# A change to a kernel

A Trainium2 kernel in raw Bass. Each change is traced through the code before it is run; then its result is given, and at the end why.

## The inputs

From the reference program:

~~~python
kernel_name = 'mk_perceiver_d1_seqx_r4_e4efa0'
~~~

The reference program's inputs, by name, type and shape:

~~~text
x: float32 [8, 64, 256]
ctx_1024: float32 [8, 1024, 256]
L0_xattn_Wq: float32 [256, 1024]
L0_xattn_Wkv: float32 [256, 2048]
L0_xattn_Wo: float32 [1024, 256]
L0_xattn_ln1_w: float32 [256]
L0_xattn_ln1_b: float32 [256]
L0_xattn_ln2_w: float32 [256]
L0_xattn_ln2_b: float32 [256]
L0_attn_norm_w: float32 [256]
L0_attn_norm_b: float32 [256]
L0_attn_W_in: float32 [256, 1024]
L0_attn_conv_w: float32 [512, 4]
L0_attn_conv_b: float32 [512]
L0_attn_x_proj_w: float32 [512, 33]
L0_attn_dt_w: float32 [512]
L0_attn_dt_b: float32 [512]
L0_attn_A_log: float32 [512, 16]
L0_attn_D: float32 [512]
L0_attn_W_out: float32 [512, 256]
L0_ffn_combine_weights: float32 [2048, 8]
L0_ffn_top_idx: int32 [512, 8]
L0_ffn_W1: float32 [8, 256, 1024]
L0_ffn_b1: float32 [8, 1024]
L0_ffn_W2: float32 [8, 1024, 256]
L0_ffn_b2: float32 [8, 256]
~~~

## The kernel

This version passes the check below. Parts that the changes do not touch are left out, as marked.

~~~python
from contextlib import ExitStack
import concourse.bass as bass
from concourse import mybir
F32 = mybir.dt.float32
F32R = mybir.dt.float32r
BF16 = mybir.dt.bfloat16
I32 = mybir.dt.int32
ALU = mybir.AluOpType
ACT = mybir.ActivationFunctionType
X = mybir.AxisListType.X
ds = bass.ds
P = 128
EPS = 1e-5
def perceiver_kernel(nc, x, ctx_in, Wq, Wkv, Wo, ln1_w, ln1_b, ln2_w, ln2_b,
                     norm_w, norm_b, W_in, conv_w, conv_b, x_proj_w, dt_w, dt_b, A_log, D_skip, W_out,
                     combine_w, top_idx, W1, b1, W2, b2, out):
    B, L, C = x.shape
    S = ctx_in.shape[1]
# ... lines 19 to 21 left out
    CK = C // P
    SJ = S // P
    T = B * L
    TT = T // P
    BP = P // L
    DI = conv_w.shape[0]
    DT = DI // P
    TAPS = conv_w.shape[1]
    NS = A_log.shape[1]
# ... lines 31 to 38 stand in the diff
    assert HP == MISC and C == 2 * P and P == 2 * L and SJ == 8 and TT * P == T == 512
    top = ExitStack()
    with top:
        def sem(name):
            return top.enter_context(nc.semaphore(name))
        def sb(stack, name, shape, dt=F32):
            return stack.enter_context(nc.sbuf_tensor(name, shape, dt))
        def row(v):
            return v.rearrange("(a d) -> a d", a=1)
        ident = sb(top, "ident", [P, P])
        x1 = sb(top, "x1", [P, TT, C])
        q_t = sb(top, "q_t", [P, HP, T])
        psum = top.enter_context(nc.psum_tensor("psum", [P, 8, 512], F32))
# ... lines 52 to 105 left out
        mam = ExitStack()
        room = q_t[:].rearrange("p h t -> p (h t)")
        used = [0]
        def part(*shape):
            size = 1
            for n in shape:
                size *= n
            view = room[:, used[0]:used[0] + size]
            used[0] += size
            return view.rearrange("p (a b) -> p a b", b=shape[-1])
        win = part(CK, 2 * DI)
        wout = part(DT, C)
        wxp = part(DT, NX)
        convw = part(DT, TAPS)
# ... lines 120 to 142 stand in the diff
        trstd = sb(mam, "trstd", [P, TT])
# ... lines 144 to 184 stand in the diff
            "s_id", "s_pstat", "s_pln", "s_platt", "s_pevac", "s_pq", "s_pqe", "s_pwk", "s_pwke", "s_plo"))
        s_cst, s_cmv, s_cvar, s_crs, s_cnm, s_csh, s_cz, s_cw, s_cn, s_khi, s_klo, s_qcur = (sem(n) for n in (
            "s_cst", "s_cmv", "s_cvar", "s_crs", "s_cnm", "s_csh", "s_cz", "s_cw", "s_cn", "s_khi", "s_klo",
            "s_qcur"))
        s_misc, s_mhi, s_mlo = sem("s_misc"), sem("s_mhi"), sem("s_mlo")
        s_latl, s_latm = sem("s_latl"), sem("s_latm")
        (s_lg, s_mx, s_nb, s_exp, s_expl, s_tA, s_tB, s_tC, s_hA, s_hB, s_hC, s_lA, s_lB, s_lC,
         s_den, s_rd, s_pv, s_y, s_yt, s_yte, s_o, s_oe) = (sem(n) for n in (
             "s_lg", "s_mx", "s_nb", "s_exp", "s_expl", "s_tA", "s_tB", "s_tC", "s_hA", "s_hB", "s_hC",
             "s_lA", "s_lB", "s_lC", "s_den", "s_rd", "s_pv", "s_y", "s_yt", "s_yte", "s_o", "s_oe"))
        s_wo, s_woe = sem("s_wo"), sem("s_woe")
        (m_stat, m_ln, m_xt, m_xte, m_xz, m_xze, m_zz, m_conv, m_xc, m_dbc, m_dhi, m_dlo, m_dt0, m_dtu, m_dta,
         m_dtx, m_sel, m_aneg, m_b, m_bs, m_c, m_dec, m_z0, m_drv, m_scan, m_rd, m_acc, m_y, m_out) = (
# ... lines 198 to 206 stand in the diff
            if hp >= n:
                return b, slot, hp - n
            if isinstance(b, int) and b == 0:
                return None
            return b - 1, 1 - slot, hp - n + HP
        def apart(eng):
            eng.sem_inc(s_apart, 1)
        def misc_count(b, m):
            return MISC * b + m + 1
        def misc_dst(slot, m, hi):
# ... lines 217 to 220 left out
            return (kvt_hi if hi else kvt_lo)[slot][:, k, h * 512:(h + 1) * 512]
        def misc_src(m):
            return MB.rearrange("p (a l) -> p a l", l=L) if m < 4 else MB
        def all_steps(loops, body, drain):
            body(0, 0, True, None)
            with loops.Fori(0, B // 2 - 1) as p:
                body(2 * p + 1, 1, True, None)
# ... lines 228 to 233 stand in the diff
            sp.dma_start(x_lat[:], x.rearrange("b l c -> l b c")).then_inc(ld_xlat, 16)
            sp.dma_start(ctx_nat[:], ctx_in[0].rearrange("(p j) c -> p j c", j=SJ)).then_inc(ld_ctx, 16)
            for i, v in enumerate((ln2_w, ln2_b)):
                sp.dma_start(ln2wb[:, i, :], row(v).to_broadcast((L, C))).then_inc(ld_vec2, 16)
            wkv = Wkv.rearrange("(k p) n -> p k n", p=P)
            sp.dma_start(wk_nat[:], wkv[:, :, 0:INNER]).then_inc(ld_wk, 16)
            for i, v in enumerate((ln1_w, ln1_b)):
                sp.dma_start(ln1wb[:, i, :], row(v).to_broadcast((P, C))).then_inc(ld_vec, 16)
            sp.dma_start(wq_sb[:], Wq.rearrange("(k p) n -> p k n", p=P)).then_inc(ld_wq, 16)
            sp.dma_start(wv[:], wkv[:, :, INNER:2 * INNER]).then_inc(ld_wvo, 16)
            sp.dma_start(wo[:], Wo.rearrange("(h p) n -> p h n", p=P)).then_inc(ld_wvo, 16)
            sp.dma_start(x1[:], x.rearrange("(t b) l c -> (b l) t c", b=BP)).then_inc(ld_wvo, 16)
            with sp.Fori(1, B) as b:
                sp.wait_ge(s_misc, MISC * b)
                sp.wait_ge(s_klo, b)
                sp.dma_start(ctx_nat[:], ctx_in[ds(b, 1)].rearrange("a (p j) c -> p (a j) c", j=SJ))\
                    .then_inc(ld_ctx, 16)
            sp.wait_ge(s_qcur, B)
            sp.dma_start(win[:], W_in.rearrange("(k p) n -> p k n", p=P)).then_inc(ld_mam, 16)
            sp.dma_start(wout[:], W_out.rearrange("(k p) n -> p k n", p=P)).then_inc(ld_mam, 16)
            sp.dma_start(wxp[:], x_proj_w.rearrange("(k p) n -> p k n", p=P)).then_inc(ld_mam, 16)
            sp.dma_start(convw[:], conv_w.rearrange("(k p) n -> p k n", p=P)).then_inc(ld_mam, 16)
            with nc.allow_non_contiguous_dma(reason="four short vectors"):
                for i, v in enumerate((conv_b, dt_w, dt_b, D_skip)):
                    sp.dma_start(dvec[:, i, :], v.rearrange("(k p) -> p k", p=P)).then_inc(ld_mam, 16)
# ... lines 259 to 281 stand in the diff
            done = [0]
            def link(ins):
                done[0] += 1
                ins.then_inc(s_pool, 1)
                pool.wait_ge(s_pool, done[0])
            link(pool.memset(ident[:], 0.0))
            pool.affine_select(out=ident[:], in_=ident[:], compare_op=ALU.not_equal, fill=1.0, base=0,
                               pattern=[[-1, P]], channel_multiplier=1).then_inc(s_id, 1)
# ... lines 290 to 300 left out
            def context(b, slot):
# ... lines 302 to 314 left out
                shape = (P, SJ // 2, C)
# ... lines 316 to 331 left out
            pool.tensor_tensor(lat_lo[:], x_lat[:], lat_hi[:].bitcast(F32), ALU.subtract).then_inc(s_plat, 1)
# ... lines 333 to 338 left out
            pool.wait_ge(s_woe, B // 2)
            link(pool.memset(thalf[:], -0.5))
            link(pool.memset(xpad[:], 0.0))
            pool.tensor_scalar(ident_r[:], ident[0:NX, 0:NX], 1.0, 0.0, ALU.mult, ALU.add).then_inc(m_sel, 1)
            pool.wait_ge(m_stat, 1)
            pool.tensor_scalar(tvar[:], tmv[:, :, 1], 1.0, EPS, ALU.mult, ALU.add)
# ... lines 345 to 365 stand in the diff
        @block.vector
        def _(dve):
            done = [0]
            def link(ins):
                done[0] += 1
                ins.then_inc(s_dve, 1)
                dve.wait_ge(s_dve, done[0])
# ... lines 373 to 472 left out
            def drain(b, slot, pair):
                step(b, slot, 0, False, False, pair)
                for hp in (1, 2, 3):
                    p3 = back(b, slot, hp, 3)
                    if p3[0] is not b:
                        dve.wait_ge(s_yt, count(p3[0], p3[2]))
                        dve.tensor_copy(y_t[:], OC[:, 0:C].rearrange("p (k m) -> p k m", k=CK)).then_inc(s_yte, 1)
                    if hp == 3:
                        dve.wait_ge(s_wo, pair + 1)
                        dve.tensor_tensor(x1[:, ds(pair, 1), :], x1[:, ds(pair, 1), :], MB[:, 0:C].unsqueeze(1),
# ... lines 483 to 490 stand in the diff
                    last = dve.tensor_scalar(dst[:, t, :], x1[:, t, :], tmv[:, t, 0:1], rstd[:, t:t + 1],
                                             ALU.subtract, ALU.mult)
            link(last)
            dve.wait_ge(ld_mam, 16 * 11)
            link(dve.tensor_tensor(xn[:], xn[:], nwb[:, 0:1, :].to_broadcast((P, TT, C)), ALU.mult))
            dve.tensor_tensor(xn[:], xn[:], nwb[:, 1:2, :].to_broadcast((P, TT, C)), ALU.add).then_inc(m_ln, 1)
            dve.wait_ge(m_xt, 1)
            link(dve.tensor_copy(xn_t[:], LG))
            dve.sem_inc(m_xte, 1)
            for d in range(DT):
                dve.wait_ge(m_xze, d + 1)
                o = conv[:, d, :].rearrange("p (b l) -> p b l", l=L)
                link(dve.tensor_scalar(o, xpad[:, d, :, 0:L], convw[:, d, 0:1], dvec[:, 0, d:d + 1],
                                       ALU.mult, ALU.add))
                for k in range(1, TAPS):
                    ins = dve.scalar_tensor_tensor(out=o, in0=xpad[:, d, :, k:k + L], scalar=convw[:, d, k:k + 1],
                                                   in1=o, op0=ALU.mult, op1=ALU.add)
# ... lines 508 to 519 stand in the diff
            dve.tensor_tensor(dtx[:], dts[:], xc[:], ALU.mult).then_inc(m_dtx, 1)
            for n in range(NS):
                i = n % 2
                dve.wait_ge(m_z0, n + 1)
                dve.wait_ge(m_drv, n + 1)
                flat = "p a b -> p (a b)"
                dve.tensor_tensor_scan(state[i][:].rearrange(flat), dec[i][:].rearrange(flat),
                                       drive[i][:].rearrange(flat), 0.0, ALU.mult, ALU.add).then_inc(m_scan, 1)
                dve.wait_ge(m_scan, n + 1)
# ... lines 529 to 533 left out
            dve.wait_ge(m_acc, NS)
# ... lines 535 to 537 left out
            dve.tensor_tensor(conv[:], conv[:], zs[:], ALU.mult).then_inc(m_y, 1)
            for t in range(TT):
                dve.wait_ge(m_y, 2 + t)
                link(dve.tensor_tensor(mres[:, t, :], mres[:, t, :], psum[:, 4 + t, 0:C], ALU.add))
                dve.tensor_tensor(x1[:, t, :], x1[:, t, :], mres[:, t, :], ALU.add).then_inc(m_out, 1)
            dve.wait_ge(m_out, TT)
            stats(x1, fstat, fmv, TT).then_inc(f_stat, 1)
            dve.wait_ge(f_rs, 1)
# ... lines 546 to 587 stand in the diff
                act.wait_ge(s_pwk, g + 1)
                act.activation(wk_t[:, 2 * g:2 * g + 2, :], TP[g % 2].rearrange("p (a c) -> p a c", c=C), ACT.Copy)\
                    .then_inc(s_pwke, 1)
            act.wait_ge(s_pevac, 1)
            act.activation(latt_hi[:], LG, ACT.Copy).then_inc(s_pevac, 1)
            for t in range(HP):
                act.wait_ge(s_pq, t + 1)
                act.activation(q_t[:, t, :], psum[:, 4 + t % 2, :], ACT.Copy).then_inc(s_pqe, 1)
            act.wait_ge(s_pqe, HP)
            act.activation(q_cur[:], q_t[:, :, 0:L], ACT.Copy).then_inc(s_qcur, 1)
# ... lines 598 to 602 left out
            def tail_hi(part, now):
                b, slot, hp = now
                u = hp % 2
                turned, high, where, t0, t1 = {"A": (s_tA, s_hA, TP[0], 0, 4), "B": (s_tB, s_hB, TP[1], 4, 8),
# ... lines 607 to 612 left out
            def mean_value(now):
# ... lines 614 to 616 left out
                before = back(b, slot, hp, 1)
# ... lines 618 to 626 left out
            def step(b, slot, hp, live, more, pair):
# ... lines 628 to 635 left out
                if live:
                    act.wait_ge(s_nb, count(b, hp))
                    act.activation(prob[:], LG.rearrange("p a n -> p (a n)"), ACT.Exp,
                                   bias=nbias[slot][:, hp:hp + 1], scale=SCALE,
# ... lines 640 to 642 left out
                    act.activation(prob_lat[hp % 2][:], LAT[:, hp * L:(hp + 1) * L], ACT.Exp,
                                   bias=nbias[slot][:, hp:hp + 1], scale=SCALE,
# ... lines 645 to 661 left out
            act.wait_ge(ld_mam, 16 * 11)
            act.activation(a_neg[:], a_neg[:], ACT.Exp).then_inc(m_aneg, 1)
            act.wait_ge(m_aneg, 1)
            act.activation(a_neg[:], a_neg[:], ACT.Copy, scale=-1.0).then_inc(m_aneg, 1)
            act.wait_ge(m_ln, 1)
            for t in range(2 * DT):
                act.wait_ge(m_xz, t + 1)
                if t < DT:
                    act.activation(xpad[:, t, :, TAPS - 1:], psum[:, t % 2, :].rearrange("p (b l) -> p b l", l=L),
# ... lines 671 to 676 stand in the diff
            act.wait_ge(m_dbc, 1)
            act.activation(dbc_hi[:], psum[0:NX, 2, :], ACT.Copy).then_inc(m_dhi, 1)
            for d in range(DT):
                act.wait_ge(m_dtu, d + 1)
                act.activation(read[0][:, d, :], state[0][:, d, :], ACT.Abs).then_inc(s_act, 1)
            for d in range(DT):
                act.wait_ge(s_act, d + 1)
                act.activation(read[0][:, d, :], read[0][:, d, :], ACT.Exp, scale=-1.0).then_inc(s_act, 1)
            for d in range(DT):
                act.wait_ge(s_act, DT + d + 1)
                act.activation(read[1][:, d, :], read[0][:, d, :], ACT.Ln, bias=1.0).then_inc(m_dta, 1)
            act.wait_ge(m_dtx, 1)
            for n in range(NS):
# ... lines 690 to 693 left out
                act.activation(bmat[i][:], psum[:, 4 + 3 * i, :], ACT.Copy).then_inc(m_bs, 1)
                if n >= 2:
                    act.wait_ge(m_scan, n - 1)
# ... lines 697 to 710 stand in the diff
            pe.wait_ge(ld_wk, 16)
            for g in range(HP // 2):
                if g >= 2:
                    pe.wait_ge(s_pwke, g - 1)
                for a in range(2):
                    for k in range(CK):
                        last = pe.transpose(TP[g % 2][:, (2 * a + k) * P:(2 * a + k + 1) * P],
                                            wk_nat[:, k, (2 * g + a) * P:(2 * g + a + 1) * P], ident[:])
# ... lines 719 to 778 left out
            def turn(now, part):
# ... lines 780 to 786 left out
                before = back(b, slot, hp, 1)
# ... lines 788 to 794 left out
            def times_rows(now):
# ... lines 796 to 799 left out
                before = back(b, slot, hp, 1)
# ... lines 801 to 811 left out
            def turn_value(now):
                b, slot, hp = now
                pe.wait_ge(s_y, count(b, hp))
                before = back(b, slot, hp, 1)
# ... lines 816 to 876 left out
            for k in range(CK):
                for t in range(TT):
                    last = pe.transpose(psum[:, k, t * P:(t + 1) * P], xn[:, t, k * P:(k + 1) * P], ident[:])
            last.then_inc(m_xt, 1)
            pe.wait_ge(m_xte, 1)
            for t in range(2 * DT):
                if t >= 2:
                    pe.wait_ge(m_xze, t - 1)
                for k in range(CK):
# ... lines 886 to 895 stand in the diff
                same = ident_r[:, r:r + 1].to_broadcast((NX, P))
                pe.matmul(where, same, dbc_hi[:], start=True, stop=False)
                return pe.matmul(where, same, dbc_lo[:], start=False, stop=True)
            spread(psum[:, 3, :], 0).then_inc(m_dt0, 1)
            pe.wait_ge(m_xze, 2 * DT)
            pe.wait_ge(m_dtx, 1)
            def spread_in(n):
                if n >= 2:
                    pe.wait_ge(m_bs, n - 1)
                spread(psum[:, 4 + 3 * (n % 2), :], 1 + n).then_inc(m_b, 1)
            def spread_out(n):
# ... lines 907 to 912 stand in the diff
            for n in range(NS):
                if n + 2 < NS:
                    spread_in(n + 2)
                pe.wait_ge(m_rd, n + 1)
                for d in range(DT):
                    last = pe.matmul(psum[:, d, :], ident[:], read[n % 2][:, d, :], start=(n == 0),
                                     stop=(n == NS - 1))
# ... lines 920 to 979 stand in the diff
        'L0_attn_W_out', 'L0_ffn_combine_weights', 'L0_ffn_top_idx', 'L0_ffn_W1', 'L0_ffn_b1', 'L0_ffn_W2',
        'L0_ffn_b2']
_OUTS = [((8, 64, 256), 'float32')]
def kernel(**inputs):
# ... lines 984 to 989 left out
    for name in _INS:
        a = _np.ascontiguousarray(inputs[name])
        arrays[f"in_{name}_dram"] = a
        args.append(nc.dram_tensor(f"in_{name}_dram", a.shape, _mybir.dt.from_np(a.dtype), kind="ExternalInput").ap())
    for i, (shape, dtype) in enumerate(_OUTS):
        dt = _mybir.dt.from_np(_np.dtype(dtype))
        args.append(nc.dram_tensor(f"out_{i}_dram", shape, dt, kind="ExternalOutput").ap())
# ... lines 997 to 1000 left out
~~~

## The check

Each version is built for the chip and then run in the instruction-level simulator with its race detector on. The run must end, and the outputs must be finite and agree with the reference within bounds. A version can fail by a data race, a semaphore race, a deadlock, NaN or inf, wrong values, a read of memory that it has not written, or a refusal by the build. The simulator fills memory that was never written with NaN and refuses most reads of bytes that still belong to an earlier tile.

## Change 1, to the kernel above

~~~diff
--- before.py
+++ after.py
@@ -31,8 +31,10 @@
     NX = x_proj_w.shape[1]
     E, _, FF = W1.shape
     FT = FF // P
-    SLOTS = top_idx.shape[0]
-    SC = SLOTS // P
+    SC = top_idx.shape[0] // P
+    RING = 4
+    EG = E // RING
+    ROUNDS = T // P
     SCALE = float(DH) ** -0.5
     GT = 4
     MISC = 8
@@ -120,23 +122,32 @@
         dvec = part(4, DT)
         a_neg = part(DT, NS)
         nwb = part(2, C)
+        idx_rows = part(3, SC * E)
+        pick = sb(mam, "pick", [P, TT, E, P], F32R)
+        w1, w2 = [sb(mam, "w1_0", [P, CK, FF])], [sb(mam, "w2_0", [P, FT, C])]
+        onehot = sb(mam, "onehot", [P, SC * E, P], BF16)
+        onetile = sb(mam, "onetile", [P, SC * E, TT], BF16)
+        place_f = sb(mam, "place_f", [P, SC * E])
+        tile_f = sb(mam, "tile_f", [P, SC * E])
+        iota_i = sb(mam, "iota_i", [P, P], I32)
+        iota_f = sb(mam, "iota_f", [P, P])
+        before = sb(mam, "before", [P, P], BF16)
+        ones = sb(mam, "ones", [P, P], BF16)
+        valid = sb(mam, "valid", [P, TT, E], BF16)
+        slot_of = sb(mam, "slot_of", [P, TT, E])
+        most = sb(mam, "most", [P, 1])
+        most_i = sb(mam, "most_i", [P, 1], I32)
+        comb = sb(mam, "comb", [P, TT, E])
+        coef = sb(mam, "coef", [P, TT, E])
+        coef_hl = sb(mam, "coef_hl", [P, TT, E, 2], F32R)
+        b1_rows = sb(mam, "b1_rows", [E * FT, P])
+        b1_t = sb(mam, "b1_t", [P, E * FT])
         mres = sb(mam, "mres", [P, TT, C])
-        xn = sb(mam, "xn", [P, TT, C])
-        xn_t = sb(mam, "xn_t", [P, CK, T])
-        xpad = sb(mam, "xpad", [P, DT, B, L + TAPS - 1])
         conv = sb(mam, "conv", [P, DT, T])
-        xc = sb(mam, "xc", [P, DT, T])
-        zs = sb(mam, "zs", [P, DT, T])
-        dts = sb(mam, "dts", [P, DT, T])
-        dtx = sb(mam, "dtx", [P, DT, T])
         ident_r = sb(mam, "ident_r", [NX, NX], F32R)
         dbc_hi = sb(mam, "dbc_hi", [NX, T], F32R)
         dbc_lo = sb(mam, "dbc_lo", [NX, T], F32R)
         bmat = [sb(mam, f"bmat{i}", [P, T]) for i in range(2)]
-        dec = [sb(mam, f"dec{i}", [P, DT, T]) for i in range(2)]
-        drive = [sb(mam, f"drive{i}", [P, DT, T]) for i in range(2)]
-        state = [sb(mam, f"state{i}", [P, DT, T]) for i in range(2)]
-        read = [sb(mam, f"read{i}", [P, DT, T]) for i in range(2)]
         tstat = sb(mam, "tstat", [P, TT, 6])
         tmv = sb(mam, "tmv", [P, TT, 2])
         tvar = sb(mam, "tvar", [P, TT])
@@ -144,41 +155,58 @@
         tvar2 = sb(mam, "tvar2", [P, TT])
         trstd2 = sb(mam, "trstd2", [P, TT])
         thalf = sb(mam, "thalf", [P, TT])
+        front = ExitStack()
+        xn = sb(front, "xn", [P, TT, C])
+        xn_t = sb(front, "xn_t", [P, CK, T])
+        xpad = sb(front, "xpad", [P, DT, B, L + TAPS - 1])
+        front.close()
+        w1.append(sb(mam, "w1_1", [P, CK, FF]))
+        w2.append(sb(mam, "w2_1", [P, FT, C]))
+        sb(mam, "rest_of_front", [P, DT * B * (L + TAPS - 1) + TT * C + CK * T - CK * FF - FT * C])
+        steps = ExitStack()
+        dec = [sb(steps, f"dec{i}", [P, DT, T]) for i in range(2)]
+        drive = [sb(steps, f"drive{i}", [P, DT, T]) for i in range(2)]
+        steps.close()
+        for i in (2, 3):
+            w1.append(sb(mam, f"w1_{i}", [P, CK, FF]))
+            w2.append(sb(mam, f"w2_{i}", [P, FT, C]))
+        res = ExitStack()
+        read = [sb(res, f"read{i}", [P, DT, T]) for i in range(2)]
+        state = [sb(res, f"state{i}", [P, DT, T]) for i in range(2)]
+        res.close()
+        pick_t = sb(mam, "pick_t", [P, E, T], F32R)
+        xg_t = sb(mam, "xg_t", [P, CK, E, P])
+        hid = sb(mam, "hid", [P, FT, P])
+        acc_t = sb(mam, "acc_t", [P, CK, T])
+        oper = ExitStack()
+        dts = sb(oper, "dts", [P, DT, T])
+        dtx = sb(oper, "dtx", [P, DT, T])
+        xc = sb(oper, "xc", [P, DT, T])
+        zs = sb(oper, "zs", [P, DT, T])
+        oper.close()
+        coef_t = sb(mam, "coef_t", [E, T])
+        b2_sb = sb(mam, "b2_sb", [E, C])
+        coef_slot = sb(mam, "coef_slot", [P, E])
+        o_s = sb(mam, "o_s", [P, C])
+        o_hi = sb(mam, "o_hi", [P, C], F32R)
+        o_lo = sb(mam, "o_lo", [P, C], F32R)
+        f_nat = sb(mam, "f_nat", [P, TT, C])
+        f_hi = sb(mam, "f_hi", [P, TT, C], F32R)
+        f_lo = sb(mam, "f_lo", [P, TT, C], F32R)
+        res_nat = sb(mam, "res_nat", [P, TT, C])
+        fstat = sb(mam, "fstat", [P, TT, 6])
+        fmv = sb(mam, "fmv", [P, TT, 2])
+        fvar = sb(mam, "fvar", [P, TT])
+        frstd = sb(mam, "frstd", [P, TT])
+        fhalf = sb(mam, "fhalf", [P, TT])
         mam.close()
-        ffn = ExitStack()
-        w1 = [sb(ffn, f"w1_{i}", [P, CK, FF]) for i in range(2)]
-        w2 = [sb(ffn, f"w2_{i}", [P, FT, C]) for i in range(2)]
-        hid = sb(ffn, "hid", [P, FT, T])
-        f_nat = sb(ffn, "f_nat", [P, TT, C])
-        f_t = sb(ffn, "f_t", [P, CK, T])
-        acc = sb(ffn, "acc", [P, TT, C])
-        b1_rows = sb(ffn, "b1_rows", [E * FT, P])
-        b1_t = sb(ffn, "b1_t", [P, E * FT])
-        b2_sb = sb(ffn, "b2_sb", [E, C])
-        idx_i = sb(ffn, "idx_i", [P, SC, E], I32)
-        idx_f = sb(ffn, "idx_f", [P, SC, E])
-        iota_i = sb(ffn, "iota_i", [P, T], I32)
-        iota_f = sb(ffn, "iota_f", [P, T])
-        onehot = [sb(ffn, f"onehot{i}", [P, SC, T], BF16) for i in range(2)]
-        ones = sb(ffn, "ones", [P, 2], BF16)
-        comb = sb(ffn, "comb", [P, TT, E])
-        coef = sb(ffn, "coef", [P, TT, E])
-        coef_t = sb(ffn, "coef_t", [E, T])
-        fstat = sb(ffn, "fstat", [P, TT, 6])
-        fmv = sb(ffn, "fmv", [P, TT, 2])
-        fvar = sb(ffn, "fvar", [P, TT])
-        frstd = sb(ffn, "frstd", [P, TT])
-        fnm = sb(ffn, "fnm", [P, TT])
-        fshift = sb(ffn, "fshift", [P, TT])
-        fhalf = sb(ffn, "fhalf", [P, TT])
-        ffn.close()
         LG, TP, PV, LAT, OC, MB = psum[:, 0:2, :], [psum[:, 2, :], psum[:, 3, :]], psum[:, 4, 0:C], \
             psum[:, 5, :], psum[:, 6, :], psum[:, 7, :]
         ld_xlat, ld_vec, ld_wq, ld_wk, ld_wvo, ld_ctx = (sem(n) for n in (
             "ld_xlat", "ld_vec", "ld_wq", "ld_wk", "ld_wvo", "ld_ctx"))
         ld_vec2 = sem("ld_vec2")
-        ld_mam, ld_ffn, ld_out = sem("ld_mam"), sem("ld_ffn"), sem("ld_out")
-        ld_e = [sem(f"ld_e{i}") for i in range(2)]
+        ld_mam, ld_idx, ld_comb, ld_b2, ld_out = (sem(n) for n in ("ld_mam", "ld_idx", "ld_comb", "ld_b2", "ld_out"))
+        ld_e = [sem(f"ld_e{i}") for i in range(RING)]
         s_dve, s_pool, s_act, s_pe = sem("s_dve"), sem("s_pool"), sem("s_act"), sem("s_pe")
         s_apart, s_psc, s_plat, m_rs, f_rs = (sem(n) for n in ("s_apart", "s_psc", "s_plat", "m_rs", "f_rs"))
         s_id, s_pstat, s_pln, s_platt, s_pevac, s_pq, s_pqe, s_pwk, s_pwke, s_plo = (sem(n) for n in (
@@ -198,9 +226,11 @@
             sem("m_" + n) for n in (
                 "stat ln xt xte xz xze zz conv xc dbc dhi dlo dt0 dtu dta dtx sel aneg b bs c dec z0 drv scan rd "
                 "acc y out").split())
-        (f_stat, f_ln, f_x, f_xe, f_b1, f_cast, f_iota, f_oh, f_cnt, f_coef, f_ct, f_cte, f_b2, f_h, f_he, f_o,
-         f_oe, f_done) = (sem("f_" + n) for n in (
-             "stat ln x xe b1 cast iota oh cnt coef ct cte b2 h he o oe done").split())
+        r_idx, r_tab, r_oh, r_cnt, r_val, r_pre, r_pos, r_b1, r_b1e = (sem("r_" + n) for n in (
+            "idx tab oh cnt val pre pos b1 b1e").split())
+        (f_stat, f_ln, f_hi_done, f_lo_done, f_hl, f_ct, f_cte, f_pick, f_turn, f_turned, f_cs, f_cse, f_gat, f_gate,
+         f_h, f_he, f_o, f_os, f_oh, f_ol, f_sc, f_sce, f_b2, f_shift, f_all, f_fin, f_done) = (sem("f_" + n) for n in (
+             "stat ln hi lo hl ct cte pick turn turned cs cse gat gate h he o os oh ol sc sce b2 shift all fin done").split())
         def count(b, hp):
             return HP * b + hp + 1
         def back(b, slot, hp, n):
@@ -228,6 +258,12 @@
                 body(2 * p + 2, 0, True, p)
             body(B - 1, 1, False, None)
             drain(B, 0, B // 2 - 1)
+        def further_rounds(eng, do_round):
+            eng.wait_ge(r_pos, 2)
+            longest = eng.value_load(most_i[0:1, 0:1], min_val=0, max_val=T)
+            with eng.If(longest > P):
+                with eng.Fori(1, ROUNDS) as r:
+                    do_round(r)
         block = top.enter_context(nc.Block())
         @block.sync
         def _(sp):
@@ -259,23 +295,35 @@
             sp.dma_start(a_neg[:], A_log.rearrange("(k p) n -> p k n", p=P)).then_inc(ld_mam, 16)
             for i, v in enumerate((norm_w, norm_b)):
                 sp.dma_start(nwb[:, i, :], row(v).to_broadcast((P, C))).then_inc(ld_mam, 16)
-            sp.wait_ge(m_out, TT)
-            sp.dma_start(idx_i[:], top_idx.rearrange("(j p) e -> p j e", p=P)).then_inc(ld_ffn, 16)
-            sp.dma_start(comb[:], combine_w[0:T, :].rearrange("(t p) e -> p t e", p=P)).then_inc(ld_ffn, 16)
-            sp.dma_start(b1_rows[:], b1.rearrange("e (f p) -> (e f) p", p=P)).then_inc(ld_ffn, 16)
-            sp.dma_start(b2_sb[:], b2).then_inc(ld_ffn, 16)
+            with nc.allow_non_contiguous_dma(reason="a short table"):
+                sp.dma_start(idx_rows[:, 0, :].bitcast(I32).rearrange("p (j e) -> p j e", e=E),
+                             top_idx.rearrange("(j p) e -> p j e", p=P)).then_inc(ld_idx, 16)
             def load_expert(e, i):
                 sp.dma_start(w1[i][:], W1[ds(e, 1)].rearrange("a (k p) n -> p (a k) n", p=P)).then_inc(ld_e[i], 16)
                 sp.dma_start(w2[i][:], W2[ds(e, 1)].rearrange("a (k p) n -> p (a k) n", p=P)).then_inc(ld_e[i], 16)
+            sp.wait_ge(s_woe, B // 2)
+            sp.dma_start(comb[:], combine_w[0:T, :].rearrange("(t p) e -> p t e", p=P)).then_inc(ld_comb, 16)
+            sp.dma_start(b1_rows[:], b1.rearrange("e (f p) -> (e f) p", p=P)).then_inc(ld_comb, 16)
             load_expert(0, 0)
+            sp.wait_ge(m_conv, DT)
+            sp.wait_ge(m_xz, 2 * DT)
             load_expert(1, 1)
-            with sp.Fori(1, E // 2) as q:
-                for i in range(2):
-                    sp.wait_ge(f_o, TT * (2 * q - 1 + i))
-                    load_expert(2 * q + i, i)
+            sp.wait_ge(m_scan, NS)
+            load_expert(2, 2)
+            load_expert(3, 3)
+            sp.wait_ge(m_y, 1)
+            sp.dma_start(b2_sb[:], b2).then_inc(ld_b2, 16)
+            for e in range(RING, E):
+                sp.wait_ge(f_o, e - RING + 1)
+                load_expert(e, e % RING)
+            def more_loads(r):
+                for e in range(E):
+                    sp.wait_ge(f_o, E * r + e - RING + 1)
+                    load_expert(e, e % RING)
+            further_rounds(sp, more_loads)
             for t in range(TT):
                 sp.wait_ge(f_done, t + 1)
-                sp.dma_start(out.rearrange("(t b) l c -> t (b l) c", b=BP)[t], acc[:, t, :]).then_inc(ld_out, 16)
+                sp.dma_start(out.rearrange("(t b) l c -> t (b l) c", b=BP)[t], res_nat[:, t, :]).then_inc(ld_out, 16)
             sp.wait_ge(ld_out, 16 * TT)
         @block.gpsimd
         def _(pool):
@@ -345,21 +393,28 @@
             link(pool.tensor_scalar(tvar2[:], tmv[:, :, 1], 1.0 + EPS, EPS * EPS, ALU.mult, ALU.add))
             pool.tensor_tensor(trstd[:], tvar[:], thalf[:], ALU.pow)
             pool.tensor_tensor(trstd2[:], tvar2[:], thalf[:], ALU.pow).then_inc(m_rs, 1)
+            link(pool.memset(ones[:], 1.0))
+            link(pool.affine_select(out=before[:], in_=ones[:], compare_op=ALU.is_ge, fill=0.0, base=0,
+                                    pattern=[[1, P]], channel_multiplier=-1))
+            link(pool.iota(iota_i[:], pattern=[[1, P]], base=0, channel_multiplier=0))
+            link(pool.tensor_copy(iota_f[:], iota_i[:]))
+            pool.sem_inc(r_tab, 1)
+            pool.wait_ge(r_pos, 2)
+            link(pool.tensor_scalar(coef_hl[:, :, :, 0], coef[:], 1.0, 0.0, ALU.mult, ALU.add))
+            pool.tensor_tensor(coef_hl[:, :, :, 1], coef[:], coef_hl[:, :, :, 0].bitcast(F32), ALU.subtract)\
+                .then_inc(f_hl, 1)
             for n in range(NS):
                 i = n % 2
-                pool.wait_ge(m_dec, n + 1)
-                pool.memset(dec[i][:].rearrange("p a (b l) -> p (a b) l", l=L)[:, :, 0:1], 0.0).then_inc(m_z0, 1)
                 pool.wait_ge(m_bs, n + 1)
                 pool.wait_ge(m_dtx, 1)
                 if n >= 2:
                     pool.wait_ge(m_scan, n - 1)
                 pool.tensor_tensor(drive[i][:], dtx[:], bmat[i][:].unsqueeze(1).to_broadcast((P, DT, T)),
                                    ALU.mult).then_inc(m_drv, 1)
+                pool.wait_ge(m_dec, n + 1)
+                pool.memset(dec[i][:].rearrange("p a (b l) -> p (a b) l", l=L)[:, :, 0:1], 0.0).then_inc(m_z0, 1)
             pool.wait_ge(m_out, TT)
             link(pool.memset(fhalf[:], -0.5))
-            link(pool.memset(ones[:], 1.0))
-            link(pool.iota(iota_i[:], pattern=[[1, T]], base=0, channel_multiplier=0))
-            pool.sem_inc(f_iota, 1)
             pool.wait_ge(f_stat, 1)
             link(pool.tensor_scalar(fvar[:], fmv[:, :, 1], 1.0, EPS, ALU.mult, ALU.add))
             pool.tensor_tensor(frstd[:], fvar[:], fhalf[:], ALU.pow).then_inc(f_rs, 1)
@@ -483,8 +538,20 @@
                                           ALU.add).then_inc(s_woe, 1)
             dve.wait_ge(ld_wvo, 48)
             all_steps(dve, body, drain)
+            dve.wait_ge(ld_idx, 16)
+            index = idx_rows[:].bitcast(I32)
+            dve.tensor_scalar(index[:, 1, :], index[:, 0, :], P - 1, None, ALU.bitwise_and)
+            link(dve.tensor_scalar(index[:, 2, :], index[:, 0, :], P.bit_length() - 1, None, ALU.arith_shift_right))
             dve.wait_ge(s_woe, B // 2)
+            dve.tensor_copy(place_f[:], index[:, 1, :])
+            dve.tensor_copy(tile_f[:], index[:, 2, :]).then_inc(r_idx, 1)
             stats(x1, tstat, tmv, TT).then_inc(m_stat, 1)
+            dve.wait_ge(r_tab, 1)
+            dve.wait_ge(r_idx, 1)
+            dve.tensor_tensor(onetile[:], iota_f[:, 0:TT].unsqueeze(1).to_broadcast((P, SC * E, TT)),
+                              tile_f[:].unsqueeze(2).to_broadcast((P, SC * E, TT)), ALU.is_equal)
+            dve.tensor_tensor(onehot[:], iota_f[:].unsqueeze(1).to_broadcast((P, SC * E, P)),
+                              place_f[:].unsqueeze(2).to_broadcast((P, SC * E, P)), ALU.is_equal).then_inc(r_oh, 1)
             dve.wait_ge(m_rs, 1)
             for rstd, dst in ((trstd2, xn), (trstd, mres)):
                 for t in range(TT):
@@ -508,12 +575,37 @@
                     if k < TAPS - 1:
                         link(ins)
                 ins.then_inc(m_conv, 1)
+            dve.wait_ge(r_cnt, 1)
+            counts = psum[:, 7, 0:TT * E].rearrange("p (e t) -> p t e", t=TT)
+            dve.tensor_scalar(valid[:], counts, 1.0, None, ALU.min).then_inc(r_val, 1)
+            dve.wait_ge(ld_comb, 32)
+            dve.tensor_tensor(coef[:], counts, comb[:], ALU.mult).then_inc(r_val, 1)
             dve.wait_ge(m_dhi, 1)
             dve.tensor_tensor(dbc_lo[:], psum[0:NX, 2, :], dbc_hi[:].bitcast(F32), ALU.subtract).then_inc(m_dlo, 1)
+            dve.wait_ge(r_pre, 1)
+            link(dve.tensor_tensor(slot_of[:], psum[:, 7, 64:64 + TT * E].rearrange("p (t e) -> p t e", e=E),
+                                   valid[:], ALU.mult))
+            dve.tensor_scalar(slot_of[:], slot_of[:], 1.0, None, ALU.subtract).then_inc(r_pos, 1)
+            link(dve.tensor_reduce(most[:], psum[:, 7, 128:128 + E], X, ALU.max))
+            dve.tensor_copy(most_i[:], most[:]).then_inc(r_pos, 1)
             dve.wait_ge(m_dt0, 1)
             for d in range(DT):
                 dve.tensor_scalar(state[0][:, d, :], psum[:, 3, :], dvec[:, 1, d:d + 1], dvec[:, 2, d:d + 1],
                                   ALU.mult, ALU.add).then_inc(m_dtu, 1)
+            def picks(r):
+                if not isinstance(r, int):
+                    dve.wait_ge(f_cs, r)
+                    dve.wait_ge(f_gat, EG * CK * r)
+                    apart(dve)
+                    dve.tensor_scalar(slot_of[:], slot_of[:], -float(P), None, ALU.add).then_inc(f_shift, 1)
+                    dve.wait_ge(f_shift, r)
+                    apart(dve)
+                dve.tensor_tensor(pick[:].rearrange("p t e s -> p (t e) s"),
+                                  iota_f[:].unsqueeze(1).to_broadcast((P, TT * E, P)),
+                                  slot_of[:].rearrange("p t e -> p (t e)").unsqueeze(2).to_broadcast((P, TT * E, P)),
+                                  ALU.is_equal).then_inc(f_pick, 1)
+            dve.wait_ge(r_pos, 2)
+            picks(0)
             dve.wait_ge(m_dta, DT)
             link(dve.scalar_tensor_tensor(out=dts[:], in0=state[0][:], scalar=0.0, in1=read[1][:],
                                           op0=ALU.max, op1=ALU.add))
@@ -546,42 +638,43 @@
             for t in range(TT):
                 last = dve.tensor_scalar(f_nat[:, t, :], x1[:, t, :], fmv[:, t, 0:1], frstd[:, t:t + 1],
                                          ALU.subtract, ALU.mult)
-            last.then_inc(f_ln, 1)
-            dve.wait_ge(ld_ffn, 64)
-            dve.tensor_copy(idx_f[:], idx_i[:]).then_inc(f_cast, 1)
-            dve.wait_ge(f_iota, 1)
-            dve.tensor_copy(iota_f[:], iota_i[:]).then_inc(f_cast, 1)
-            dve.wait_ge(f_cast, 2)
-            for e in range(E):
-                if e >= 2:
-                    dve.wait_ge(f_cnt, e - 1)
-                for j in range(SC):
-                    last = dve.tensor_scalar(onehot[e % 2][:, j, :], iota_f[:], idx_f[:, j, e:e + 1], None,
-                                             ALU.is_equal)
-                last.then_inc(f_oh, 1)
-            dve.wait_ge(f_cnt, E)
-            dve.tensor_tensor(coef[:], psum[:, 4, 0:TT * E].rearrange("p (e t) -> p t e", t=TT), comb[:], ALU.mult)\
-                .then_inc(f_coef, 1)
-            dve.wait_ge(f_x, 1)
-            dve.tensor_copy(f_t[:], LG).then_inc(f_xe, 1)
-            dve.wait_ge(f_b1, 1)
-            dve.tensor_copy(b1_t[:], psum[:, 5, 0:E * FT]).then_inc(f_xe, 1)
-            dve.wait_ge(f_ct, 1)
-            dve.tensor_copy(coef_t[:], psum[0:E, 6, :]).then_inc(f_cte, 1)
+                last.then_inc(f_ln, 1)
             for t in range(TT):
-                dve.wait_ge(f_b2, t + 1)
-                dve.tensor_tensor(acc[:, t, :], x1[:, t, :], psum[:, 4 + t, 0:C], ALU.add).then_inc(f_oe, 1)
-            with dve.Fori(0, E // 2) as q:
-                for i in range(2):
-                    for t in range(TT):
-                        dve.wait_ge(f_o, TT * (2 * q + i) + t + 1)
-                        dve.wait_ge(f_oe, TT * (2 * q + i + 1) )
-                        dve.scalar_tensor_tensor(out=acc[:, t, :], in0=psum[:, 4 + t, 0:C],
-                                                 scalar=coef[:, t, ds(2 * q + i, 1)], in1=acc[:, t, :],
-                                                 op0=ALU.mult, op1=ALU.add).then_inc(f_oe, 1)
+                dve.wait_ge(f_hi_done, t + 1)
+                dve.tensor_tensor(f_lo[:, t, :], f_nat[:, t, :], f_hi[:, t, :].bitcast(F32), ALU.subtract)\
+                    .then_inc(f_lo_done, 1)
+            for k in range(CK):
+                dve.wait_ge(f_b2, k + 1)
+                dve.tensor_copy(acc_t[:, k, :], psum[:, 6 + k, :]).then_inc(f_sce, 1)
+            def expert_round(r):
+                dve.wait_ge(f_cs, r + 1)
+                apart(dve)
+                dve.tensor_reduce(coef_slot[:], psum[:, 4, 0:2 * E].rearrange("p (e h) -> p e h", h=2), X, ALU.add)\
+                    .then_inc(f_cse, 1)
+                dve.wait_ge(f_cse, r + 1)
+                apart(dve)
+                with dve.Fori(0, EG) as q:
+                    for i in range(RING):
+                        e = E * r + RING * q + i
+                        dve.wait_ge(f_o, e + 1)
+                        dve.tensor_scalar(o_s[:], psum[:, 4 + i % 2, 0:C], coef_slot[:, ds(RING * q + i, 1)], None,
+                                          ALU.mult).then_inc(f_os, 1)
+                        dve.wait_ge(f_oh, e + 1)
+                        dve.tensor_tensor(o_lo[:], o_s[:], o_hi[:].bitcast(F32), ALU.subtract).then_inc(f_ol, 1)
+                    dve.wait_ge(f_sc, EG * r + q + 1)
+                    dve.wait_ge(f_sce, CK * (EG * r + q + 1))
+                    for k in range(CK):
+                        dve.tensor_tensor(acc_t[:, k, :], acc_t[:, k, :], psum[:, 6 + k, :], ALU.add)\
+                            .then_inc(f_sce, 1)
+            expert_round(0)
+            def next_round(r):
+                picks(r)
+                expert_round(r)
+            further_rounds(dve, next_round)
+            dve.sem_inc(f_all, ROUNDS)
             for t in range(TT):
-                dve.wait_ge(f_oe, TT * E + t + 1)
-                dve.sem_inc(f_done, 1)
+                dve.wait_ge(f_fin, t + 1)
+                dve.tensor_tensor(res_nat[:, t, :], x1[:, t, :], psum[:, t, 0:C], ALU.add).then_inc(f_done, 1)
         @block.scalar
         def _(act):
             for g in range(HP // 2):
@@ -671,6 +764,8 @@
                                    ACT.Copy).then_inc(m_xze, 1)
                 else:
                     act.activation(zs[:, t - DT, :], psum[:, t % 2, :], ACT.Silu).then_inc(m_xze, 1)
+            act.wait_ge(r_b1, 1)
+            act.activation(b1_t[:], psum[:, 6, 0:E * FT], ACT.Copy).then_inc(r_b1e, 1)
             for d in range(DT):
                 act.wait_ge(m_conv, d + 1)
                 act.activation(xc[:, d, :], conv[:, d, :], ACT.Silu).then_inc(m_xc, 1)
@@ -697,14 +792,39 @@
                 for d in range(DT):
                     last = act.activation(dec[i][:, d, :], dts[:, d, :], ACT.Exp, scale=a_neg[:, d, n:n + 1])
                 last.then_inc(m_dec, 1)
-            act.wait_ge(f_xe, 2)
-            with act.Fori(0, E // 2) as q:
-                for i in range(2):
-                    e = 2 * q + i
-                    for f in range(FT):
-                        act.wait_ge(f_h, FT * e + f + 1)
-                        act.activation(hid[:, f, :], psum[:, f % 4, :], ACT.Gelu_apprx_tanh,
-                                       bias=b1_t[:, ds(FT * e + f, 1)]).then_inc(f_he, 1)
+            def turned(r, half):
+                for e in range(half * RING, (half + 1) * RING):
+                    act.wait_ge(f_turn, E * r + e + 1)
+                    act.activation(pick_t[:, e, :], psum[:, 4 + e % RING, :], ACT.Copy).then_inc(f_turned, 1)
+            def expert_round(r):
+                for g in range(EG):
+                    for k in range(CK):
+                        act.wait_ge(f_gat, CK * EG * r + CK * g + k + 1)
+                        act.activation(xg_t[:, k, g * RING:(g + 1) * RING, :],
+                                       psum[:, CK * g + k, :].rearrange("p (e s) -> p e s", s=P), ACT.Copy)\
+                            .then_inc(f_gate, 1)
+                with act.Fori(0, EG) as q:
+                    for i in range(RING):
+                        e = E * r + RING * q + i
+                        for f in range(FT):
+                            act.wait_ge(f_h, FT * e + f + 1)
+                            act.activation(hid[:, f, :], psum[:, f % 4, 0:P], ACT.Gelu_apprx_tanh,
+                                           bias=b1_t[:, ds(FT * (RING * q + i) + f, 1)]).then_inc(f_he, 1)
+                        act.wait_ge(f_os, e + 1)
+                        act.activation(o_hi[:], o_s[:], ACT.Copy).then_inc(f_oh, 1)
+            turned(0, 0)
+            turned(0, 1)
+            act.wait_ge(f_ct, 1)
+            act.activation(coef_t[:], psum[0:E, 5, :], ACT.Copy).then_inc(f_cte, 1)
+            for t in range(TT):
+                act.wait_ge(f_ln, t + 1)
+                act.activation(f_hi[:, t, :], f_nat[:, t, :], ACT.Copy).then_inc(f_hi_done, 1)
+            expert_round(0)
+            def next_round(r):
+                turned(r, 0)
+                turned(r, 1)
+                expert_round(r)
+            further_rounds(act, next_round)
         @block.tensor
         def _(pe):
             pe.wait_ge(s_id, 1)
@@ -886,10 +1006,28 @@
                     last = pe.matmul(psum[:, t % 2, :], win[:, k, t * P:(t + 1) * P], xn_t[:, k, :],
                                      start=(k == 0), stop=(k == CK - 1))
                 last.then_inc(m_xz, 1)
+            pe.wait_ge(ld_comb, 32)
+            pe.transpose(psum[:, 6, 0:E * FT], b1_rows[:], ident[0:E * FT, 0:E * FT]).then_inc(r_b1, 1)
+            pe.wait_ge(r_oh, 1)
+            for e in range(E):
+                for j in range(SC):
+                    last = pe.matmul(psum[:, 7, e * TT:(e + 1) * TT], onehot[:, j * E + e, :],
+                                     onetile[:, j * E + e, :], start=(j == 0), stop=(j == SC - 1))
+            last.then_inc(r_cnt, 1)
             for d in range(DT):
                 pe.wait_ge(m_xc, d + 1)
                 last = pe.matmul(psum[0:NX, 2, :], wxp[:, d, :], xc[:, d, :], start=(d == 0), stop=(d == DT - 1))
             last.then_inc(m_dbc, 1)
+            pe.wait_ge(r_val, 2)
+            upto = psum[:, 7, 64:64 + TT * E].rearrange("p (t e) -> p t e", e=E)
+            pe.matmul(upto, before[:], valid[:], start=True, stop=False)
+            for t in range(TT - 1):
+                pe.matmul(upto[:, t + 1:, :], ones[:], valid[:, t:t + 1, :].to_broadcast((P, TT - 1 - t, E)),
+                          start=False, stop=(t == TT - 2))
+            for t in range(TT):
+                last = pe.matmul(psum[:, 7, 128:128 + E], ones[:], valid[:, t, :], start=(t == 0),
+                                 stop=(t == TT - 1))
+            last.then_inc(r_pre, 1)
             pe.wait_ge(m_dlo, 1)
             pe.wait_ge(m_sel, 1)
             def spread(where, r):
@@ -907,6 +1045,8 @@
                 if n >= 2:
                     pe.wait_ge(m_rd, n - 1)
                 spread(psum[:, 5 + n % 2, :], 1 + NS + n).then_inc(m_c, 1)
+            pe.wait_ge(r_pos, 2)
+            pe.wait_ge(r_b1e, 1)
             for n in range(2):
                 spread_in(n)
                 spread_out(n)
@@ -920,60 +1060,103 @@
                 last.then_inc(m_acc, 1)
                 if n + 2 < NS:
                     spread_out(n + 2)
+            def turn_picks(r, half):
+                for e in range(half * RING, (half + 1) * RING):
+                    if half == 1:
+                        pe.wait_ge(f_turned, E * r + e - RING + 1)
+                    for t in range(TT):
+                        last = pe.transpose(psum[:, 4 + e % RING, t * P:(t + 1) * P], pick[:, t, e, :].bitcast(F32),
+                                            ident[:])
+                    last.then_inc(f_turn, 1)
+            pe.wait_ge(f_pick, 1)
+            pe.wait_ge(m_bs, NS)
+            pe.wait_ge(m_rd, NS)
+            turn_picks(0, 0)
             pe.wait_ge(m_y, 1)
             for t in range(TT):
+                pe.wait_ge(f_turned, t + 1)
                 for d in range(DT):
                     last = pe.matmul(psum[:, 4 + t, 0:C], conv[:, d, t * P:(t + 1) * P], wout[:, d, :],
                                      start=(d == 0), stop=(d == DT - 1))
                 last.then_inc(m_y, 1)
+            def slot_weights(r):
+                pe.wait_ge(f_hl, 1)
+                pe.wait_ge(f_turned, E * r + RING + 1)
+                for e in range(E):
+                    for t in range(TT):
+                        last = pe.matmul(psum[:, 4, 2 * e:2 * e + 2], pick[:, t, e, :], coef_hl[:, t, e, :],
+                                         start=(t == 0), stop=(t == TT - 1))
+                last.then_inc(f_cs, 1)
+            def expert_round(r):
+                for g in range(EG):
+                    for k in range(CK):
+                        for t in range(TT):
+                            for part in (f_hi, f_lo):
+                                last = pe.matmul(psum[:, CK * g + k, :], part[:, t, k * P:(k + 1) * P],
+                                                 pick[:, t, g * RING:(g + 1) * RING, :].rearrange("p e s -> p (e s)"),
+                                                 start=(t == 0 and part is f_hi), stop=(t == TT - 1 and part is f_lo))
+                        last.then_inc(f_gat, 1)
+                pe.wait_ge(f_gate, CK * EG * (r + 1))
+                def to_tokens(q, i):
+                    pe.wait_ge(f_ol, E * r + RING * q + i + 1)
+                    if i == 0:
+                        pe.wait_ge(f_sce, CK * (EG * r + q + 1))
+                    for k in range(CK):
+                        for part in (o_hi, o_lo):
+                            last = pe.matmul(psum[:, 6 + k, :], part[:, k * P:(k + 1) * P],
+                                             pick_t[:, ds(RING * q + i, 1), :].rearrange("p e t -> p (e t)"),
+                                             start=(i == 0 and part is o_hi), stop=(i == RING - 1 and part is o_lo))
+                    return last
+                apart(pe)
+                with pe.Fori(0, EG) as q:
+                    for i in range(RING):
+                        e = E * r + RING * q + i
+                        pe.wait_ge(ld_e[i], 32 * (EG * r + q + 1))
+                        for f in range(FT):
+                            if f >= 4:
+                                pe.wait_ge(f_he, FT * e + f - 3)
+                            for k in range(CK):
+                                last = pe.matmul(psum[:, f % 4, 0:P], w1[i][:, k, f * P:(f + 1) * P],
+                                                 xg_t[:, k, ds(RING * q + i, 1), :].rearrange("p e s -> p (e s)"),
+                                                 start=(k == 0), stop=(k == CK - 1))
+                            last.then_inc(f_h, 1)
+                        if i > 0:
+                            to_tokens(q, i - 1)
+                        pe.wait_ge(f_he, FT * (e + 1))
+                        if i == 0:
+                            pe.wait_ge(f_cse, r + 1)
+                        for f in range(FT):
+                            last = pe.matmul(psum[:, 4 + i % 2, 0:C], hid[:, f, :], w2[i][:, f, :],
+                                             start=(f == 0), stop=(f == FT - 1))
+                        last.then_inc(f_o, 1)
+                    to_tokens(q, RING - 1).then_inc(f_sc, 1)
             pe.wait_ge(m_out, TT)
-            pe.wait_ge(f_iota, 1)
-            for e in range(E):
-                pe.wait_ge(f_oh, e + 1)
-                for t in range(TT):
-                    for j in range(SC):
-                        last = pe.matmul(psum[:, 4, e * TT + t:e * TT + t + 1],
-                                         onehot[e % 2][:, j, t * P:(t + 1) * P], ones[:, 0:1],
-                                         start=(j == 0), stop=(j == SC - 1))
-                last.then_inc(f_cnt, 1)
-            pe.wait_ge(f_ln, 1)
-            for k in range(CK):
-                for t in range(TT):
-                    last = pe.transpose(psum[:, k, t * P:(t + 1) * P], f_nat[:, t, k * P:(k + 1) * P], ident[:])
-            last.then_inc(f_x, 1)
-            pe.wait_ge(ld_ffn, 64)
-            pe.transpose(psum[:, 5, 0:E * FT], b1_rows[:], ident[0:E * FT, 0:E * FT]).then_inc(f_b1, 1)
-            pe.wait_ge(f_coef, 1)
+            turn_picks(0, 1)
+            slot_weights(0)
+            pe.wait_ge(f_turned, E)
             for t in range(TT):
-                last = pe.transpose(psum[0:E, 6, t * P:(t + 1) * P], coef[:, t, :], ident[:])
+                last = pe.transpose(psum[0:E, 5, t * P:(t + 1) * P], coef[:, t, :], ident[:])
             last.then_inc(f_ct, 1)
             pe.wait_ge(f_cte, 1)
-            pe.wait_ge(f_xe, 2)
+            pe.wait_ge(ld_b2, 16)
+            for k in range(CK):
+                pe.matmul(psum[:, 6 + k, :], b2_sb[:, k * P:(k + 1) * P], coef_t[:], start=True, stop=True)\
+                    .then_inc(f_b2, 1)
+            pe.wait_ge(f_lo_done, TT)
+            expert_round(0)
+            def next_round(r):
+                pe.wait_ge(f_pick, r + 1)
+                pe.wait_ge(f_sce, CK * (EG * r + 1))
+                turn_picks(r, 0)
+                turn_picks(r, 1)
+                slot_weights(r)
+                expert_round(r)
+            further_rounds(pe, next_round)
+            pe.wait_ge(f_all, ROUNDS)
             for t in range(TT):
-                pe.matmul(psum[:, 4 + t, 0:C], coef_t[:, t * P:(t + 1) * P], b2_sb[:], start=True, stop=True)\
-                    .then_inc(f_b2, 1)
-            with pe.Fori(0, E // 2) as q:
-                for i in range(2):
-                    e = 2 * q + i
-                    pe.wait_ge(ld_e[i], 32 * (q + 1))
-                    for f in range(FT):
-                        if f >= 4:
-                            pe.wait_ge(f_he, FT * e + f - 3)
-                        elif i == 1:
-                            pe.wait_ge(f_he, FT * e)
-                        else:
-                            pe.wait_ge(f_he, FT * e)
-                        for k in range(CK):
-                            last = pe.matmul(psum[:, f % 4, :], w1[i][:, k, f * P:(f + 1) * P], f_t[:, k, :],
-                                             start=(k == 0), stop=(k == CK - 1))
-                        last.then_inc(f_h, 1)
-                    pe.wait_ge(f_he, FT * e + FT)
-                    for t in range(TT):
-                        pe.wait_ge(f_oe, TT * e + t + 1)
-                        for f in range(FT):
-                            last = pe.matmul(psum[:, 4 + t, 0:C], hid[:, f, t * P:(t + 1) * P], w2[i][:, f, :],
-                                             start=(f == 0), stop=(f == FT - 1))
-                        last.then_inc(f_o, 1)
+                for k in range(CK):
+                    last = pe.transpose(psum[:, t, k * P:(k + 1) * P], acc_t[:, k, t * P:(t + 1) * P], ident[:])
+                last.then_inc(f_fin, 1)
 _INS = ['x', 'ctx_1024', 'L0_xattn_Wq', 'L0_xattn_Wkv', 'L0_xattn_Wo', 'L0_xattn_ln1_w', 'L0_xattn_ln1_b',
         'L0_xattn_ln2_w', 'L0_xattn_ln2_b', 'L0_attn_norm_w', 'L0_attn_norm_b', 'L0_attn_W_in', 'L0_attn_conv_w',
         'L0_attn_conv_b', 'L0_attn_x_proj_w', 'L0_attn_dt_w', 'L0_attn_dt_b', 'L0_attn_A_log', 'L0_attn_D',
~~~

### Trace

1. Hunks in order.
- Constants: `SC`, `RING = 4`, `EG = E // RING`, `ROUNDS = 4`.
- SBUF: `idx_rows` joins the `q_t` room. The routing tiles (`pick`, `onehot`, `onetile`, `slot_of`, `comb`, `coef`, `b1_t`) and `w1_0/w2_0` open the `mam` stack.
- Aliases: `front` under `w1_1/w2_1`, `steps` under `w1_2..w2_3`, `res` under `pick_t, xg_t, hid, acc_t`, `oper` under `coef_t .. fhalf`.
- New semaphores `ld_idx, ld_comb, ld_b2, r_*, f_*`, and `further_rounds`.
- SP: index load, `comb`/`b1_rows`, ring of four expert loads.
- Pool: tables, `coef_hl`, the `dec` memset moved after `drive`.
- DVE: index split, one-hots, counts from bank 7, `picks`, expert rounds.
- ACT: `b1_t` from bank 6, `pick_t`, `xg_t`, `hid`, `o_hi`.
- PE: counts, prefix sums, pick transposes, gather, experts, scatter.

2. Shapes. `mean E`: the gather writes banks `CK*g+k` and the prefix sits at column 64 after `TT*E` counts. `turned` covers two halves of `RING`, so E = 8, EG = 2, `TT*E` = 32. `b1_rows` has `E*FT` ≤ 128 partitions. DT = 4 fits accumulating in banks `0..DT-1` beside spreads in 4 to 7. The `steps` block holds 4 × 8 KiB = 32 KiB. Two expert pairs fit it if a pair is 16 KiB, which gives FF = 1024 and FT = 8. The space total cannot be formed, because lines 52 to 105 are left out.

3. Do the early tiles overlap attention memory still in use? The `mam` stack reuses the bytes of the attention stack. `comb`, `b1_rows` and expert 0 load after `sp.wait_ge(s_woe, B // 2)`. Pool tables follow `pool.wait_ge(s_woe, B // 2)`. `place_f`/`tile_f` follow the DVE's `s_woe` wait. `idx_rows` lies in `q_t`, loaded after `s_qcur >= B` like `win`. These waits close the question.

4. Index split on DVE. The `bitwise_and` into `index[:, 1, :]` has no increment. The shift into `index[:, 2, :]` is linked, and the copies come after that wait. The Trainium skill, "PSUM — Partial Sum Buffer", gives the VectorE queue as strict FIFO. The linked wait on the later instruction therefore stands between the write and the read, the same form as `link(last)`.

5. Bank 7, counts. PE writes columns `e*4..e*4+3` after the xz matmuls. The earlier user `MB` belongs to attention, ended before `m_ln` and `m_xte`. The groups run one after another, so a later `start=True` clears bits only and leaves finished data. DVE reads after `r_cnt >= 1`. PE writes the prefix only after `r_val >= 2`.

6. `r_val`. The increments are 1 for `valid` and 1 for `coef`, both from DVE, and the wait is for 2. `slot_of` reads `valid` after `r_pre`, which follows `r_val >= 2`. `r_pos` has two DVE increments and every wait is for 2. Spreads into banks 7 and 6 come after `pe.wait_ge(r_pos, 2)` and `pe.wait_ge(r_b1e, 1)`.

7. Prefix values. `before[p, j]` is kept where j − p ≥ 0, an inclusive count within a tile. The `ones` matmuls add earlier tiles into `upto[:, t+1:, :]`. `slot_of = upto*valid − 1` gives −1 for unpicked tokens, which matches no iota value. The total at columns 128..135 starts a new group after `upto` has stopped.

8. Deadlock in the Mamba part? Pool waits for `r_pos >= 2` before its scan loop. DVE raises `r_pos` after `r_pre`, `m_dhi` and `ld_comb`. None needs the pool's loop; `r_oh` needs `r_tab`, given before. ACT waits `r_b1`, which PE gives after the xz loop. For n = 0 the pool waits `m_bs 1`, `m_dtx 1`, then `m_dec 1`, all independent of `m_z0`. No cycle appears.

9. Alias `front`/expert 1. The load waits for `m_conv >= DT` (last reads of `xpad`) and `m_xz >= 2*DT` (last reads of `xn_t`). `xn` was read by transposes before `m_xt`, earlier in the same PE chain. Experts 2 and 3 wait for `m_scan >= NS`, the last read of `dec` and `drive`.

10. Alias `res`/`pick_t`. `read0` and `read1` take bytes 0 to 16 KiB, exactly `pick_t` (8 × 512 × 4 B). ACT writes `pick_t[:, 0..3]` after `f_turn`. PE raises `f_turn` from transposes issued after the last matmuls that read `read[n % 2]`. Matmuls complete in program order per the Trainium skill, "TensorE: Matmul & The Clock Gate". `pe.wait_ge(m_rd, NS)` covers the DVE writes of `read`. Whether lines 535 to 537 use `read` is not printed. `acc_t` (28 to 32 KiB, in `state1`) is written after `m_out`.

11. Alias `oper`. `coef_t` takes 0 to 2 KiB and `b2_sb` 2 to 3 KiB, both in `dts`. `b2_sb` loads after `m_y >= 1`, which follows all scans and so all `dec` reads of `dts`. The rest is written after `m_out`.

12. Banks 4 to 7 after the scan. `turn_picks(0, 0)` follows `m_bs >= NS` and `m_rd >= NS`. The output matmul for tile t waits `f_turned >= t+1`. `turn_picks(0, 1)` follows `m_out >= TT`. `slot_weights` writes bank 4 after `f_turned >= 5`. The coef transpose into bank 5 and the b2 matmuls into 6 and 7 follow `f_turned >= 8`.

13. Expert round 0. Gather writes banks 0 to 3 and ACT copies each after `f_gat`; PE waits `f_gate >= 4`. For e = 1, f = 0..3, bank reuse is covered by `f_he >= FT` waited in e = 0. ACT's rewrite of `hid` follows `f_h` from matmuls issued after the previous w2 matmuls. Bank `4 + i % 2` for e follows `f_ol >= e` in `to_tokens`, and `f_cse` for the first. `o_s` for e+1 follows `f_o`, which comes after that `f_ol`. `o_hi` and `o_lo` for e+1 follow `f_os`, after the `to_tokens` matmuls of e.

14. `f_sce`. The b2 copies give 2. With q = 0, PE and DVE wait 2, and the adds give 4. With q = 1 they wait 4, ending at 6. `next_round` at r = 1 waits `2*(2+1)` = 6, which agrees. `ld_e[i]` gains 32 per load; q = 1 waits 64, loaded after `f_o >= e − 3`.

15. The end. `dve.sem_inc(f_all, ROUNDS)` is a sequencer instruction. It follows the last adds into `acc_t`, which carry `then_inc(f_sce, 1)`, with no wait on `f_sce` between. PE's last `f_sce` wait is 4, in `to_tokens(1, 0)`. PE then waits `f_all >= 4` and transposes `acc_t`. The PSUM page warns that a sequencer increment waits only for dispatch, not completion. The passing code precedes its `sem_inc` calls with `link` or a wait (`m_xte`, `f_done` after `f_oe`). Here no printed line waits for `f_sce >= 6`. The `r_pos` wait and `value_load` in `further_rounds` do not order against the adds.

16. Weighing. Step 15 leaves the DVE write of `acc_t[:, k, :]` and the PE read of it without a completion edge on every schedule. A build refusal on space or operand types cannot be shown from the printed lines. The forecast is a data race on `acc_t` at the final transposes.

Verdict before the run: it fails with a data race (chance of passing: 24 in 100).

### Result

The version failed with a data race.

~~~text
RaceCondition: Single-core race (core 0)
READ(acc_t) without proper synchronization with prior op WRITE(acc_t) which is DVE instruction #946, but this READ is only synchronized with DVE instructions through #945.
Prior Instruction I-1664 : DVE TensorTensor wait:S[f_sce]>=R[DVE_tmp_1661] out=[dt.float32@acc_t_set:[[1024, 128], [1, 512]]] in=[dt.float32@acc_t_set:[[1024, 128], [1, 512]], dt.float32@psum_set+3072:[[4096, 128], [1, 512]]] op=AluOpType.add  update:S[f_sce]++1
Current Instruction I-7283 :  PE Matmult wait:S[f_all]>=4 out=[dt.float32@psum_set:[[4096, 128], [1, 128]]] in=[dt.float32@ident_set:[[128, 128], [1, 128]], dt.float32@acc_t_set:[[1024, 128], [1, 128]]] start_tensor_calc=True stop_tensor_calc=True is_transpose=True tile_size=(128, 128) tile_position=(0, 0) 
~~~

## Trying a fix

Step 15 found it: the final transpose holds only `f_all` >= 4, and DVE add #946 into `acc_t` is uncovered, PE reaching #945. Each round must end with a DVE wait for its own `f_sce` total; placed in `expert_round`, it counts correctly whether or not further rounds run.

~~~diff
--- before.py
+++ after.py
@@ -667,4 +667,6 @@
                         dve.tensor_tensor(acc_t[:, k, :], acc_t[:, k, :], psum[:, 6 + k, :], ALU.add)\
                             .then_inc(f_sce, 1)
+                dve.wait_ge(f_sce, CK * (EG * r + EG + 1))
+                apart(dve)
             expert_round(0)
             def next_round(r):
~~~

After round 0 the wait asks 2 * (2 + 2 - 1) = 6, two b2 copies plus four adds; after r = 3 it asks 18, again the exact total. So `f_all` rises only after the adds have landed, and no `f_sce` increment depends on PE's final wait. The new risk is small: a register-valued wait beside a loop edge, kept apart as elsewhere. Values of the new routing and the output stage are still unseen. Chance of passing: 83 in 100.

The patched version passed the check.

The run confirms that the wait closes the reported race, in the simulator only; the patched version was not run on a chip. It cures the fault: `f_all` now rises only after the adds complete. With further rounds it also holds the next `picks` until then. "Each round must end" is stricter than the race needs: only the last round run needs the wait, since the next round's adds already wait for the count of the round before. No printed line shows whether the checked inputs give `longest > P`, so the pass may cover only the wait for 6 of round 0. The forecast's "2 * (2 + 2 - 1) = 6" is not the patched expression: at r = 0 that gives 2 * (0 + 2 + 1) = 6. No run tested the added `apart(dve)` alone.

## Why change 1 failed

The rule comes from the Trainium skill, "PSUM — Partial Sum Buffer": an increment made by the sequencer waits for earlier instructions to be dispatched, not completed. The passing kernel had no `acc_t`; its `dve.sem_inc(f_done, 1)` followed a wait on `f_oe`. By that page a chip running the failing version could transpose `acc_t` before the last expert group's sum lands (not run).

The trace in hindsight. The forecast was right, and step 15 decided it. Two sentences there are too wide: "PE's last `f_sce` wait is 4, in `to_tokens(1, 0)`" and "Here no printed line waits for `f_sce >= 6`". PE's `next_round` waits for 6 at r = 1, as step 14 says, but only when `longest > P`. The last round then ends at 18 against a highest wait of 16, so the gap stays. The counts of step 14 hold. Step 2 inferred E = 8, DT = 4 and FF = 1024 from bank use and fit, not from printed shapes, and the byte ranges of step 10 and the extent of `dts` in step 11 rest on that inference. Step 10 left the use of `read` to left-out lines. The patched version passed, which settles the build doubt of step 16 and, for the simulator only, the aliases of steps 9 to 11.

To carry over. Where a change signals another engine with a bare `sem_inc`, list the accesses of the signalling engine that the waiting engine's reads or writes must follow. Check that each is known to be complete: either the signalling engine, before the `sem_inc`, waits for a count that shows it or executes an explicit drain, or the waiting engine waits for such a count itself.
